# Rebalancing the two-head value mix of the L2F phase between VectorE, ScalarE and TensorE

A Trainium2 kernel in raw Bass, reviewed for correctness before it was run.

## The reference

~~~python
import numpy as np
import jax
import jax.numpy as jnp
def _softmax(x, axis=-1):
    return jax.nn.softmax(x, axis=axis)
def _gelu(x):
    return jax.nn.gelu(x, approximate=True)
def _silu(x):
    return jax.nn.silu(x)
def _sigmoid(x):
    return jax.nn.sigmoid(x)
def _layernorm(x, axis=-1, eps=1e-05):
    m = jnp.mean(x, axis=axis, keepdims=True)
    v = jnp.var(x, axis=axis, keepdims=True)
    return (x - m) / jnp.sqrt(v + eps)
def _scatter_add(tgt, idx, src, axis=0):
    return tgt.at[idx].add(src)
def _segment_sum(src, seg, n):
    return jax.ops.segment_sum(src, seg, n)
kernel_name = 'mk_gnn_preln_d4_gnn_r16_a83d61'
def setup_inputs(seed: int=0):
    np.random.seed(seed)
    _w = jnp.asarray
    def _rec_inputs():
        import jax
        import jax.numpy as jnp
        _gk = jax.random.key(seed)
        x = -0.0003713 + 1 * jax.random.normal(jax.random.fold_in(_gk, 1), (3125, 128), jnp.float32)
        src = jax.random.randint(jax.random.fold_in(_gk, 2), (50000,), 0, 3125, jnp.int32)
        dst = jax.random.randint(jax.random.fold_in(_gk, 3), (50000,), 0, 3125, jnp.int32)
        _o = jnp.argsort(dst, stable=True)
        src = src[_o]
        dst = dst[_o]
        edge_weight = jax.random.uniform(jax.random.fold_in(_gk, 12), (50000,), jnp.float32, 0.0, 0.999998)
        return (x, src, dst, edge_weight)
    x, src, dst, edge_weight = _rec_inputs()
    def _L0_gnn_setup():
        import jax, jax.numpy as jnp
        import numpy as np
        N = 6250
        E = 62500
        F_IN = 128
        F_OUT = 64
        NHOP = 2
        def _xavier(k, shape, gain=1.414):
            fan_in, fan_out = shape
            std = gain * np.sqrt(2.0 / (fan_in + fan_out))
            return (jax.random.normal(k, shape) * std).astype(jnp.float32)
        def _spmm(row, col, val, v, n):
            return jax.ops.segment_sum(val[:, None] * v[col], row, num_segments=n)
        def _adaptive_enc(y, fc, bf):
            g = jax.nn.sigmoid(y @ fc + bf)
            return jnp.where(y < 0, 0.0, y) + g * jnp.where(y > 0, 0.0, y)
        key = jax.random.key(seed)
        ks = jax.random.split(key, 8)
        x = jax.random.normal(ks[0], (N, F_IN), jnp.float32)
        edge_index = jax.random.randint(ks[1], (2, E), 0, N)
        edge_attr = jax.random.uniform(ks[2], (E,), jnp.float32)
        W0 = _xavier(ks[3], (F_IN, F_OUT))
        W1 = _xavier(ks[4], (F_IN, F_OUT))
        b0 = jnp.zeros((F_OUT,), jnp.float32)
        b1 = jnp.zeros((F_OUT,), jnp.float32)
        fc0 = _xavier(ks[5], (F_OUT, 1))
        fc1 = _xavier(ks[6], (F_OUT, 1))
        bf0 = jnp.zeros((1,), jnp.float32)
        bf1 = jnp.zeros((1,), jnp.float32)
        return dict(x=x, edge_index=edge_index, edge_attr=edge_attr, W0=W0, b0=b0, W1=W1, b1=b1, fc0=fc0, bf0=bf0, fc1=fc1, bf1=bf1)
    _L0_gnn_all = _L0_gnn_setup()
    _L0_gnn_in = {k: v for k, v in _L0_gnn_all.items() if k in ('W0', 'b0', 'W1', 'b1', 'fc0', 'bf0', 'fc1', 'bf1')}
    del _L0_gnn_all
    def _L1_gnn_setup():
        import jax, jax.numpy as jnp
        import numpy as np
        N = 2500
        E = 40000
        IN = 128
        H = 4
        C = 32
        key = jax.random.key(seed)
        ks = jax.random.split(key, 5)
        x = jax.random.normal(ks[0], (N, IN), dtype=jnp.float32)
        edge_index = jax.random.randint(ks[1], (2, E), 0, N, dtype=jnp.int64)
        W_lin = jax.random.normal(ks[2], (IN, H * C), dtype=jnp.float32) * 0.05
        b_lin = jnp.zeros((H * C,), dtype=jnp.float32)
        W_att = jax.random.normal(ks[3], (2 * H * C, H), dtype=jnp.float32) * 0.05
        b_att = jnp.zeros((H,), dtype=jnp.float32)
        return {'x': x, 'edge_index': edge_index, 'W_lin': W_lin, 'b_lin': b_lin, 'W_att': W_att, 'b_att': b_att}
    _L1_gnn_all = _L1_gnn_setup()
    _L1_gnn_in = {k: v for k, v in _L1_gnn_all.items() if k in ('W_lin', 'b_lin', 'W_att', 'b_att')}
    del _L1_gnn_all
    def _L2_gnn_setup():
        import jax, jax.numpy as jnp
        import numpy as np
        N = 625
        E = 10000
        IN = 128
        H1, C1 = (4, 128)
        H2, C2 = (2, 128)
        def transformer_conv(x, src, dst, Wq, bq, Wk, bk, Wv, bv, Ws, bs, H, C, concat):
            n = x.shape[0]
            q = (x @ Wq + bq).reshape(n, H, C)
            k = (x @ Wk + bk).reshape(n, H, C)
            v = (x @ Wv + bv).reshape(n, H, C)
            alpha = jnp.einsum('ehc,ehc->eh', q[dst], k[src]) / jnp.sqrt(jnp.float32(C))
            amax = jax.ops.segment_max(alpha, dst, num_segments=n)
            amax = jax.lax.stop_gradient(jnp.where(jnp.isfinite(amax), amax, 0.0))
            p = jnp.exp(alpha - amax[dst])
            denom = jax.ops.segment_sum(p, dst, num_segments=n) + 1e-16
            out = jax.ops.segment_sum(p[:, :, None] * v[src], dst, num_segments=n)
            out = out / denom[:, :, None]
            out = out.reshape(n, H * C) if concat else out.mean(axis=1)
            return out + x @ Ws + bs
        key = jax.random.key(seed)
        ks = jax.random.split(key, 20)
        w = lambda k, s: jax.random.normal(k, s, jnp.float32) * 0.02
        inp = {'x': jax.random.normal(ks[0], (N, IN), jnp.float32), 'edge_index': jax.random.randint(ks[1], (2, E), 0, N, jnp.int32), 'Wq1': w(ks[2], (IN, H1 * C1)), 'bq1': w(ks[3], (H1 * C1,)), 'Wk1': w(ks[4], (IN, H1 * C1)), 'bk1': w(ks[5], (H1 * C1,)), 'Wv1': w(ks[6], (IN, H1 * C1)), 'bv1': w(ks[7], (H1 * C1,)), 'Ws1': w(ks[8], (IN, H1 * C1)), 'bs1': w(ks[9], (H1 * C1,)), 'Wq2': w(ks[10], (H1 * C1, H2 * C2)), 'bq2': w(ks[11], (H2 * C2,)), 'Wk2': w(ks[12], (H1 * C1, H2 * C2)), 'bk2': w(ks[13], (H2 * C2,)), 'Wv2': w(ks[14], (H1 * C1, H2 * C2)), 'bv2': w(ks[15], (H2 * C2,)), 'Ws2': w(ks[16], (H1 * C1, C2)), 'bs2': w(ks[17], (C2,))}
        return inp
    _L2_gnn_all = _L2_gnn_setup()
    _L2_gnn_in = {k: v for k, v in _L2_gnn_all.items() if k in ('Wq1', 'bq1', 'Wk1', 'bk1', 'Wv1', 'bv1', 'Ws1', 'bs1', 'Wq2', 'bq2', 'Wk2', 'bk2', 'Wv2', 'bv2', 'Ws2', 'bs2')}
    del _L2_gnn_all
    def _L3_gnn_setup():
        import jax, jax.numpy as jnp
        import numpy as np
        N_NODES = 3125
        N_EDGES = 37500
        IN_DIM = 128
        OUT_DIM = 128
        EPS = 1e-05
        def _layernorm(x, gamma, beta):
            mu = jnp.mean(x, axis=-1, keepdims=True)
            var = jnp.mean(jnp.square(x - mu), axis=-1, keepdims=True)
            return (x - mu) * jax.lax.rsqrt(var + EPS) * gamma + beta
        key = jax.random.key(seed)
        k1, k2, k3 = jax.random.split(key, 3)
        h = jax.random.normal(k1, (N_NODES, IN_DIM), dtype=jnp.float32)
        edge_index = jax.random.randint(k2, (2, N_EDGES), 0, N_NODES, dtype=jnp.int64)
        ln_gamma = jnp.ones((IN_DIM,), dtype=jnp.float32)
        ln_beta = jnp.zeros((IN_DIM,), dtype=jnp.float32)
        W = jax.random.normal(k3, (OUT_DIM, 2 * IN_DIM), dtype=jnp.float32) * (1.0 / np.sqrt(2 * IN_DIM))
        b = jnp.zeros((OUT_DIM,), dtype=jnp.float32)
        return {'h': h, 'edge_index': edge_index, 'ln_gamma': ln_gamma, 'ln_beta': ln_beta, 'W': W, 'b': b}
    _L3_gnn_all = _L3_gnn_setup()
    _L3_gnn_in = {k: v for k, v in _L3_gnn_all.items() if k in ('ln_gamma', 'ln_beta', 'W', 'b')}
    del _L3_gnn_all
    return {'x': x, 'src': src, 'dst': dst, 'edge_weight': edge_weight, 'L0_gnn_W0': _L0_gnn_in['W0'], 'L0_gnn_b0': _L0_gnn_in['b0'], 'L0_gnn_W1': _L0_gnn_in['W1'], 'L0_gnn_b1': _L0_gnn_in['b1'], 'L0_gnn_fc0': _L0_gnn_in['fc0'], 'L0_gnn_bf0': _L0_gnn_in['bf0'], 'L0_gnn_fc1': _L0_gnn_in['fc1'], 'L0_gnn_bf1': _L0_gnn_in['bf1'], 'L1_gnn_W_lin': _L1_gnn_in['W_lin'], 'L1_gnn_b_lin': _L1_gnn_in['b_lin'], 'L1_gnn_W_att': _L1_gnn_in['W_att'], 'L1_gnn_b_att': _L1_gnn_in['b_att'], 'L2_gnn_Wq1': _L2_gnn_in['Wq1'], 'L2_gnn_bq1': _L2_gnn_in['bq1'], 'L2_gnn_Wk1': _L2_gnn_in['Wk1'], 'L2_gnn_bk1': _L2_gnn_in['bk1'], 'L2_gnn_Wv1': _L2_gnn_in['Wv1'], 'L2_gnn_bv1': _L2_gnn_in['bv1'], 'L2_gnn_Ws1': _L2_gnn_in['Ws1'], 'L2_gnn_bs1': _L2_gnn_in['bs1'], 'L2_gnn_Wq2': _L2_gnn_in['Wq2'], 'L2_gnn_bq2': _L2_gnn_in['bq2'], 'L2_gnn_Wk2': _L2_gnn_in['Wk2'], 'L2_gnn_bk2': _L2_gnn_in['bk2'], 'L2_gnn_Wv2': _L2_gnn_in['Wv2'], 'L2_gnn_bv2': _L2_gnn_in['bv2'], 'L2_gnn_Ws2': _L2_gnn_in['Ws2'], 'L2_gnn_bs2': _L2_gnn_in['bs2'], 'L3_gnn_ln_gamma': _L3_gnn_in['ln_gamma'], 'L3_gnn_ln_beta': _L3_gnn_in['ln_beta'], 'L3_gnn_W': _L3_gnn_in['W'], 'L3_gnn_b': _L3_gnn_in['b']}
def reference(x, src, dst, edge_weight, L0_gnn_W0, L0_gnn_b0, L0_gnn_W1, L0_gnn_b1, L0_gnn_fc0, L0_gnn_bf0, L0_gnn_fc1, L0_gnn_bf1, L1_gnn_W_lin, L1_gnn_b_lin, L1_gnn_W_att, L1_gnn_b_att, L2_gnn_Wq1, L2_gnn_bq1, L2_gnn_Wk1, L2_gnn_bk1, L2_gnn_Wv1, L2_gnn_bv1, L2_gnn_Ws1, L2_gnn_bs1, L2_gnn_Wq2, L2_gnn_bq2, L2_gnn_Wk2, L2_gnn_bk2, L2_gnn_Wv2, L2_gnn_bv2, L2_gnn_Ws2, L2_gnn_bs2, L3_gnn_ln_gamma, L3_gnn_ln_beta, L3_gnn_W, L3_gnn_b):
    import jax
    import jax.numpy as jnp
    def _L0_gnn_ref(x, edge_index, edge_attr, W0, b0, W1, b1, fc0, bf0, fc1, bf1):
        import jax, jax.numpy as jnp
        import numpy as np
        N = 6250
        E = 62500
        F_IN = 128
        F_OUT = 64
        NHOP = 2
        def _xavier(k, shape, gain=1.414):
            fan_in, fan_out = shape
            std = gain * np.sqrt(2.0 / (fan_in + fan_out))
            return (jax.random.normal(k, shape) * std).astype(jnp.float32)
        def _spmm(row, col, val, v, n):
            return jax.ops.segment_sum(val[:, None] * v[col], row, num_segments=n)
        def _adaptive_enc(y, fc, bf):
            g = jax.nn.sigmoid(y @ fc + bf)
            return jnp.where(y < 0, 0.0, y) + g * jnp.where(y > 0, 0.0, y)
        n = x.shape[0]
        row, col = (edge_index[0], edge_index[1])
        ones = jnp.ones((n, 1), x.dtype)
        params = [(W0, b0, fc0, bf0), (W1, b1, fc1, bf1)]
        outs = []
        for hop in range(NHOP):
            W, b, fc, bf = params[hop]
            h = x @ W
            agg, deg = (h, ones)
            for _ in range(hop + 1):
                agg = _spmm(row, col, edge_attr, agg, n)
                deg = _spmm(row, col, edge_attr, deg, n)
            safe_deg = jnp.where(deg > 0, deg, 1.0)
            y = jnp.where(deg > 0, agg / safe_deg, 0.0)
            y = y + b
            outs.append(_adaptive_enc(y, fc, bf))
        return jnp.concatenate(outs, axis=1)
    def _L1_gnn_ref(x, edge_index, W_lin, b_lin, W_att, b_att):
        import jax, jax.numpy as jnp
        import numpy as np
        N = 2500
        E = 40000
        IN = 128
        H = 4
        C = 32
        n = x.shape[0]
        row, col = (edge_index[0], edge_index[1])
        xl = x @ W_lin + b_lin
        hc = xl.shape[1]
        s_i = xl @ W_att[:hc]
        s_j = xl @ W_att[hc:]
        alpha = s_i[row] + s_j[col] + b_att
        alpha = jnp.where(alpha >= 0, alpha, 0.2 * alpha)
        amax = jax.ops.segment_max(alpha, row, num_segments=n)
        alpha = jnp.exp(alpha - amax[row])
        asum = jax.ops.segment_sum(alpha, row, num_segments=n)
        alpha = alpha / (asum[row] + 1e-16)
        xh = xl.reshape(n, H, C)
        msg = alpha[:, :, None] * xh[row]
        out = jax.ops.segment_sum(msg, col, num_segments=n)
        deg = jax.ops.segment_sum(jnp.ones((row.shape[0],), xl.dtype), col, num_segments=n)
        out = jnp.where(deg[:, None, None] > 0, out, xh)
        return out.reshape(n, H * C)
    def _L2_gnn_ref(x, edge_index, Wq1, bq1, Wk1, bk1, Wv1, bv1, Ws1, bs1, Wq2, bq2, Wk2, bk2, Wv2, bv2, Ws2, bs2):
        import jax, jax.numpy as jnp
        import numpy as np
        N = 625
        E = 10000
        IN = 128
        H1, C1 = (4, 128)
        H2, C2 = (2, 128)
        def transformer_conv(x, src, dst, Wq, bq, Wk, bk, Wv, bv, Ws, bs, H, C, concat):
            n = x.shape[0]
            q = (x @ Wq + bq).reshape(n, H, C)
            k = (x @ Wk + bk).reshape(n, H, C)
            v = (x @ Wv + bv).reshape(n, H, C)
            alpha = jnp.einsum('ehc,ehc->eh', q[dst], k[src]) / jnp.sqrt(jnp.float32(C))
            amax = jax.ops.segment_max(alpha, dst, num_segments=n)
            amax = jax.lax.stop_gradient(jnp.where(jnp.isfinite(amax), amax, 0.0))
            p = jnp.exp(alpha - amax[dst])
            denom = jax.ops.segment_sum(p, dst, num_segments=n) + 1e-16
            out = jax.ops.segment_sum(p[:, :, None] * v[src], dst, num_segments=n)
            out = out / denom[:, :, None]
            out = out.reshape(n, H * C) if concat else out.mean(axis=1)
            return out + x @ Ws + bs
        src, dst = (edge_index[0], edge_index[1])
        h = transformer_conv(x, src, dst, Wq1, bq1, Wk1, bk1, Wv1, bv1, Ws1, bs1, H1, C1, True)
        h = jax.nn.relu(h)
        out = transformer_conv(h, src, dst, Wq2, bq2, Wk2, bk2, Wv2, bv2, Ws2, bs2, H2, C2, False)
        return out
    def _L3_gnn_ref(h, edge_index, ln_gamma, ln_beta, W, b):
        import jax, jax.numpy as jnp
        import numpy as np
        N_NODES = 3125
        N_EDGES = 37500
        IN_DIM = 128
        OUT_DIM = 128
        EPS = 1e-05
        def _layernorm(x, gamma, beta):
            mu = jnp.mean(x, axis=-1, keepdims=True)
            var = jnp.mean(jnp.square(x - mu), axis=-1, keepdims=True)
            return (x - mu) * jax.lax.rsqrt(var + EPS) * gamma + beta
        src, dst = (edge_index[0], edge_index[1])
        n = h.shape[0]
        hn = _layernorm(h, ln_gamma, ln_beta)
        ones = jnp.ones((src.shape[0],), dtype=h.dtype)
        deg_out = jnp.clip(jax.ops.segment_sum(ones, src, num_segments=n), 1.0)
        deg_in = jnp.clip(jax.ops.segment_sum(ones, dst, num_segments=n), 1.0)
        inv_sqrt_out = jax.lax.rsqrt(deg_out)
        inv_sqrt_in = jax.lax.rsqrt(deg_in)
        msg_src = hn * inv_sqrt_out[:, None]
        gathered = msg_src[src]
        agg = jax.ops.segment_sum(gathered, dst, num_segments=n)
        message = agg * inv_sqrt_in[:, None]
        cat = jnp.concatenate([hn, message], axis=1)
        return cat @ W.T + b
    edge_index = jnp.stack([src, dst])
    h = jnp.maximum(_layernorm(x, axis=-1), 0.0)
    x = x + _L0_gnn_ref(h, edge_index, edge_weight, L0_gnn_W0, L0_gnn_b0, L0_gnn_W1, L0_gnn_b1, L0_gnn_fc0, L0_gnn_bf0, L0_gnn_fc1, L0_gnn_bf1)
    h = jnp.maximum(_layernorm(x, axis=-1), 0.0)
    x = x + _L1_gnn_ref(h, edge_index, L1_gnn_W_lin, L1_gnn_b_lin, L1_gnn_W_att, L1_gnn_b_att)
    h = jnp.maximum(_layernorm(x, axis=-1), 0.0)
    x = x + _L2_gnn_ref(h, edge_index, L2_gnn_Wq1, L2_gnn_bq1, L2_gnn_Wk1, L2_gnn_bk1, L2_gnn_Wv1, L2_gnn_bv1, L2_gnn_Ws1, L2_gnn_bs1, L2_gnn_Wq2, L2_gnn_bq2, L2_gnn_Wk2, L2_gnn_bk2, L2_gnn_Wv2, L2_gnn_bv2, L2_gnn_Ws2, L2_gnn_bs2)
    h = jnp.maximum(_layernorm(x, axis=-1), 0.0)
    x = x + _L3_gnn_ref(h, edge_index, L3_gnn_ln_gamma, L3_gnn_ln_beta, L3_gnn_W, L3_gnn_b)
    return x
_drawn_inputs = setup_inputs
def setup_inputs(seed=0):
    import zlib
    import numpy as np
    out = dict(_drawn_inputs(seed))
    spreads = {'L0_gnn_b0': (0.0, 0.1),
     'L0_gnn_b1': (0.0, 0.1),
     'L1_gnn_b_lin': (0.0, 0.1),
     'L1_gnn_b_att': (0.0, 0.8),
     'L3_gnn_ln_gamma': (1.0, 0.2),
     'L3_gnn_ln_beta': (0.0, 0.1),
     'L3_gnn_b': (0.0, 0.1)}
    factors = {'L1_gnn_W_att': 2.844,
     'L2_gnn_Wq1': 43.782,
     'L2_gnn_bq1': 173.056,
     'L2_gnn_Wk1': 44.572,
     'L2_gnn_bk1': 200.0,
     'L2_gnn_bv1': 8.0,
     'L2_gnn_bs1': 8.0,
     'L2_gnn_Wq2': 64.0,
     'L2_gnn_bq2': 200.0,
     'L2_gnn_Wk2': 64.0,
     'L2_gnn_bk2': 200.0,
     'L2_gnn_bv2': 5.102,
     'L2_gnn_bs2': 3.2}
    for name, (base, spread) in spreads.items():
        noise = np.random.default_rng([zlib.crc32(name.encode()), seed]).standard_normal(out[name].shape)
        drawn = base * np.exp(spread * noise) if base else spread * noise
        out[name] = jnp.asarray(drawn.astype(out[name].dtype))
    for name, factor in factors.items():
        out[name] = (out[name] * factor).astype(out[name].dtype)
    return out
~~~

## The kernel before

This version passed the check below.

Parts that the change does not touch are left out, as marked.

~~~python
import concourse.bass as bass
from concourse import mybir
from contextlib import ExitStack
class Steps:
    def __init__(self, eng, sem, i, per, first=0):
        self.eng, self.sem, self.start, self.per, self.n = eng, sem, i * per + first, per, 0
    def did(self, ins):
        self.n += 1
        ins.then_inc(self.sem, 1)
    def link(self, ins):
        self.did(ins)
        self.eng.wait_ge(self.sem, self.start + self.n)
    def end(self):
        assert self.n == self.per, (self.n, self.per)
def gnn_stack(nc, a, out):
    f32, bf16, i32 = mybir.dt.float32, mybir.dt.bfloat16, mybir.dt.int32
    ALU, ACT, AX = mybir.AluOpType, mybir.ActivationFunctionType, mybir.AxisListType.X
    ds = bass.ds
    x_in, src_in, dst_in, w_in = a["x"], a["src"], a["dst"], a["edge_weight"]
    P, F = 128, 128
    N, E = x_in.shape[0], src_in.shape[0]
    NB = -(-N // P)
    NFULL = N // P
    NREST = N - NFULL * P
    NP = NB * P
    J = 400
    HU = 8
    JE = J - HU
    JM = JE - HU
    EP = (E - P * JM) // HU
    QU = 4
    S4 = 4
    U = S4 * HU
    G = -(-(E // P + NB) // U)
    T = G * U
    TQ = T // 4
    TP = T + 1 + (P * J - E) // P
    CB = 5
    CH = NB // CB
    CN = CB * P
    BIG = float(2.0 ** 120)
    NG = J // HU
    NS = 5
    JQ = J // 4
    PER_HALF = 4
    MOVED = (G - 1) * 4 * PER_HALF
    ROUNDS_BY_DST = (JE - MOVED) // (NS * HU)
    FIRST_MOVED = JE - MOVED
    assert FIRST_MOVED == ROUNDS_BY_DST * NS * HU
    WN = 32
    PER = P // WN
    NWIN = NB * PER
    XH = -(-NB * (PER - 1) // HU)
    NX = XH * HU
    assert 0 < EP <= P and P * JM + EP * HU == E and CH * CB == NB and NG % NS == 0 and NG % 2 == 0 and G * U >= (E + NB * (P - 1)) // P
    ctx = ExitStack()
    with ctx:
        def sb(name, shape, dt=f32):
            return ctx.enter_context(nc.sbuf_tensor(name, shape, dt))
        def sem(name):
            return ctx.enter_context(nc.semaphore(name))
        def dram(name, shape, dt=f32):
            return nc.dram_tensor(name, shape, dt, kind="Internal").ap()
        RW = (3, 2)
# ... lines 65 to 88 left out
        WORK = 11264
# ... lines 90 to 129 left out
        STRIP = 512
# ... lines 131 to 188 left out
        FIRST_TILES = 6 * HU
# ... lines 190 to 212 left out
        XR = 4 * P
        MASKS = 3076
# ... lines 215 to 236 left out
        ps = ctx.enter_context(nc.psum_tensor("ps", [P, 8, 512], f32))
# ... lines 238 to 241 left out
        records_sum = ps[:, 7, 0:T]
        psum_blocks = psf[:, 0:NP].rearrange("p (b f) -> p b f", f=P)
        node1 = sb("node1", [P, NB, 16])
        node12 = sb("node12", [P, NB, 3, 4], bf16)
# ... lines 246 to 260 left out
        OVERWRITTEN = 2 * HU
# ... lines 262 to 326 left out
        NWT = 38
        block = ctx.enter_context(nc.Block())
        NLN = 9
        VAR = 6
# ... lines 331 to 342 left out
        rel_rounds = {n: r for r, n in enumerate(("L1", "L1C", "L2A", "L2D"))}
        EARLIER = {"L0h2": 1, "L3": 2, "L2D": 1}
        SHARED = {"L0h1": "sum", "L0h2": "sum", "L3": "sum", "L2A": "dot", "L2D": "dot"}
        HALVES = G * S4
        RING = {"L1C": 0, "L2A": HALVES, "L2C": 2 * HALVES, "L2D": 3 * HALVES + XH, "L2F": 4 * HALVES + XH}
        CLOSED = {"L0h1": 1, "L0h2": 2, "L1C": 3, "L2F": 4, "L3": 5}
        KEPT = {"v1": 1, "L0h1": 2, "L1C": 3, "L2C": 4}
        SCORED = {"L1": 1, "L2A": 2, "L2D": 3}
        BANKS = [range(b, min(b + 4, NB)) for b in range(0, NB, 4)]
        NBK = len(BANKS)
        TURNED = {"n0": 0, "n1": CH + 1, "n2": CH + NBK + 2, "n3": 2 * CH + NBK + 3, "n4": 3 * CH + NBK + 4}
        ROOTS = {"n0": 0, "statistics": CH}
        NORMED = {"n1": 0, "n2": NB, "n3": 2 * NB, "n3b": 3 * NB}
        VARS = {"n1": 0, "n2": 1, "n3": 2, "n3b": 3}
        HT = {"n0": 0, "n1": CH, "n2": CH + NBK, "n3b": 2 * CH + NBK, "n4": 3 * CH + NBK}
        MM = {"n0": 0, "n1": CH + 1, "n3": CH + NBK + 1, "n4": 2 * CH + NBK + 1}
        STORED = {"n0": 0, "n2": CH + 1, "n2b": 2 * CH + 2}
        FILLED = {"n2": 0, "n2b": CH, "n3": 2 * CH}
        ROWS = {"n0": 0, "n2": 16 * CH, "n2b": 32 * CH, "n3": 48 * CH}
        FREE = {"n2": 1, "n2b": 2, "n3": 3}
        ROOTD = float(F) ** -0.5
        SORTED = {"keys_ready": 1, "degrees": 2, "bases": 3, "ends": 4}
        SUMMED = {"degrees": 1, "prefix": 2, "map": 3}
        SENT = [[NG // NS - (h == NS - 1), ROUNDS_BY_DST] for h in range(NS)]
        VALUES = [sum(SENT[g]) * HU * 16 + CB * 16 for g in range(NS)]
        assert NS == CH
        HEADS = (4, 4, 2)
        def softmax_order(H):
            late = [step for h in range(H) for step in ([("merged", h)] + ([("inverse", h - 1)] if h else []))]
            return [("shifted", h) for h in range(H)] + late + [("inverse", H - 1)]
        def sm_step(n, what, h):
            return sum(len(softmax_order(H)) for H in HEADS[:n]) + softmax_order(HEADS[n]).index((what, h)) + 1
        def sm_made(n, what, h):
            return 2 * sum(HEADS[:n]) + (HEADS[n] if what == "safe" else 0) + h + 1
        def sm_turned_back(n, h, extras=False):
            return 8 + h + 1 if n == 2 else 2 * h + 1 + extras
        def q_bank(h, k):
            return ps[:, (h * HU + k) % 7, :]
        def half_no(i, h):
            return i * S4 + h
        def nth(name, i, h):
            return EARLIER.get(name, 0) * G * S4 + half_no(i, h)
        def sig(name, what):
            return ph(SHARED.get(name, name) + what)
        def credit(eng, name, what, n):
            if name not in EARLIER:
                eng.sem_inc(sig(name, what), n)
        def gathered(name, i):
            return (rounds[name] * G + i + 1) * HU * 16
        def copied(i, h):
            return (2 * (NG // 2) if h < 2 else 2 * G) * 16 + (i + 1) * 16
        def reloaded(i, h):
            return copied(G - 1, h) + (i + 1) * 16
        def extras_loaded(e):
            return reloaded(G - 1, e % S4) + (e // S4 + 1) * HU * 16
# ... lines 398 to 405 left out
        def loaded_blocks(engine, o, i, h):
            return [b for c in (0, QU) for b in nc.values_load_multi_w_load_instructions(
                blk[o][0:1, ds(i * U + h * HU + c, QU)], engines=[engine], min_val=0, max_val=NB - 1,
                skip_runtime_bounds_check_because="the sort counts block ends and takes the minimum with NB - 1")[1]]
        def tiles_of(i, h):
            return ds(i * U + h * HU, HU)
        def each_half(eng, half):
# ... lines 413 to 434 left out
        def _(sp):
# ... lines 436 to 498 left out
            def rel_rows(name, o):
# ... lines 500 to 502 left out
                with sp.Fori(0, G) as i:
                    for h in range(S4):
                        sp.wait_ge(used, rel_rounds[name] * G * S4 + half_no(i, h) + 1)
                        rows_h = relT_dram[o][tiles_of(i, h), :].rearrange("t e -> (t e)")
                        sp.dma_start(relB[:, h % 2, :], rows_h.partition_broadcast(P)).then_inc(s_relB[h % 2], 16)
                        if name == "L1":
                            dlo_h = dloT_dram[tiles_of(i, h), :].rearrange("t e -> (t e)")
                            sp.dma_start(dloB[:, h % 2, :], dlo_h.partition_broadcast(P)).then_inc(s_dloB[h % 2], 16)
            records_back(0)
# ... lines 512 to 630 left out
        def _(pool):
# ... lines 632 to 684 left out
            def gathers(name, o, table, width, landing, *ready):
# ... lines 686 to 688 left out
                def slots(i, h, again):
# ... lines 690 to 692 left out
                    nc.gpsimd.tensor_copy(idx_slot[:, h * HU:(h + 1) * HU],
                                          rec[o][:, tiles_of(i, h), 0].bitcast(i32)).then_inc(ph("indices"), 1)
                def fetch(h, ks):
                    for k in ks:
# ... lines 697 to 798 left out
        def _(dve):
            V = nc.vector
# ... lines 801 to 895 left out
            def rows_of_edges(o):
# ... lines 897 to 907 left out
                def mask(i, s):
                    g = o * NG + i * 2 + s
                    dve.wait_ge(ph("compared"), g + 1)
                    V.tensor_tensor(earlier[:, s, :].rearrange("p (k e) -> p k e", e=P), psf[:, s * 1024:s * 1024 + HU * P].rearrange("p (k e) -> p k e", e=P),
                                    lower.unsqueeze(1).to_broadcast([P, HU, P]), ALU.mult).then_inc(ph("masked"), 1)
                def then(i, s):
                    g = o * NG + i * 2 + s
# ... lines 915 to 991 left out
            def sweep_one_hots(name, o, weighted):
                def half(i, h):
                    m = nth(name, i, h)
                    dve.wait_ge(sig(name, "_product"), m + 1)
                    if weighted:
                        pair = relw[:, h % 2, :, h // 2 * 2:h // 2 * 2 + 2]
                        V.tensor_copy(pair, rec[o][:, tiles_of(i, h), 1:3]).then_inc(sig(name, "_weights"), 1)
                        dve.wait_ge(sig(name, "_weights"), m + 1)
                        for k in range(HU):
# ... lines 1001 to 1129 left out
            def scores_first(i, h):
# ... lines 1131 to 1138 left out
                V.tensor_tensor(hi, bc(dhiF[:, tiles_of(i, h)], NB),
                                bval[:, 0:NB].unsqueeze(1).to_broadcast([P, HU, NB]), ALU.is_equal).then_inc(ph("L1_high"), 1)
            def scores_then(i, h):
                s = h % 2
# ... lines 1143 to 1188 left out
            def softmax_keys(n, o, H):
                R = TQ
# ... lines 1191 to 1217 left out
            def softmax(n, H, show):
                R = TQ
# ... lines 1220 to 1318 left out
            def keep_n2(i):
# ... lines 1320 to 1323 left out
                V.tensor_tensor(node1[:, i * CB:(i + 1) * CB, 0:4], ps[:, 7, 0:CB * 4].rearrange("p (b f) -> p b f", f=4),
                                qk_rows[:, :, F].unsqueeze(1).to_broadcast([P, CB, 4]), ALU.add).then_inc(ph("n2_evac"), 1)
            statistics("n2")
            for i in range(CH):
# ... lines 1328 to 1332 left out
            def scores_l2a(i, h, nxt):
# ... lines 1334 to 1356 left out
                dve.wait_ge(sig("L2A", "_reduced"), m * HU + HU + HU)
                V.tensor_tensor(alpha[:, tiles_of(i, h), :], aS[:, sl, :], pl, ALU.add).then_inc(sig("L2A", "_scored"), 1)
            def one_hots_l2a(i, h):
                s = h % 2
# ... lines 1361 to 1376 left out
            dve.sem_inc(ph("scored"), 1)
            softmax(1, 4, False)
            def plain_one_hots(m, s, rel):
                V.tensor_tensor(in_window[:, s, :].rearrange("p (k j) -> p k j", j=WN), bc(rel, WN),
                                iota_f[:, 0:WN].unsqueeze(1).to_broadcast([P, HU, WN]), ALU.is_equal).then_inc(ph("L2C_plain"), 1)
            def weighted_one_hots(m, s, weights, to):
                dve.wait_ge(ph("L2C_plain"), m + 1)
                V.tensor_tensor(ohw[to].rearrange("p (k h j) -> p k h j", h=4, j=WN),
                                in_window[:, s, :].rearrange("p (k j) -> p k j", j=WN).unsqueeze(2).to_broadcast([P, HU, 4, WN]),
                                bc(weights, WN), ALU.mult).then_inc(ph("L2C_onehot"), 1)
            def of_tiles(i, h):
                return half_no(i, h), h % 2, rel_w[:, tiles_of(i, h)], alpha[:, tiles_of(i, h), :], h, strips_of, i * S4 * QU + h * QU
            def of_extras(e):
                at = slice(e * HU, (e + 1) * HU)
# ... lines 1391 to 1457 left out
            def scores_l2d(i, h, nxt):
# ... lines 1459 to 1476 left out
                dve.wait_ge(sig("L2D", "_reduced"), m * HU + HU + HU)
                V.tensor_copy(alpha[:, tiles_of(i, h), 0:2], aS[:, sl, 0:2]).then_inc(sig("L2D", "_scored"), 1)
            dve.wait_ge(ph("ws2_moved"), 1)
            one_hots_l2d(0, 0)
            for h in range(S4):
                scores_l2d(0, h, (0, h + 1) if h < S4 - 1 else (1, 0))
            for e in range(NB - OVERWRITTEN):
                dve.wait_ge(ph("n2b_mm"), 2 * NB + e + 1)
                V.tensor_tensor(s2[:, OVERWRITTEN + e, :], ps[:, 4 + e % 4, 0:P], bl2[:, 768:896], ALU.add).then_inc(ph("n2b_evac"), 1)
            dve.wait_ge(ph("n2b_evac"), 3 * NB - OVERWRITTEN + 2)
            softmax_keys(2, 1, 2)
            link(V.tensor_tensor(x[:, :, :], x[:, :, :], s2, ALU.add))
            link(V.tensor_scalar(sums[:, :, 3], deg[0][:, :], 1.0, None, ALU.max))
            V.tensor_scalar(deg[1][:, :], deg[1][:, :], 1.0, None, ALU.max).then_inc(ph("deg_ready"), 1)
            with dve.Fori(1, G - 1) as i:
                for h in range(S4):
                    scores_l2d(i, h, (i, h + 1) if h < S4 - 1 else (i + 1, 0))
            for h in range(S4):
                scores_l2d(G - 1, h, (G - 1, h + 1) if h < S4 - 1 else None)
            dve.wait_ge(sig("L2D", "_scored"), 2 * G * S4 + 2)
            dve.sem_inc(ph("scored"), 1)
            dve.wait_ge(ph("values_kept"), 1)
            link(V.memset(zero_f, 0.0))
            dve.sem_inc(ph("sums_zero"), 1)
            softmax(2, 2, False)
            dve.wait_ge(ph("deg_root"), 1)
            link(V.reciprocal(sums[:, :, 2], sums[:, :, 1]))
            link(V.reciprocal(sums[:, :, 3], sums[:, :, 0]))
            dve.wait_ge(ph("sm_back"), 6)
            def mix(i, h):
                s = h % 2
                m = half_no(i, h)
                v = ring256[:, h * HU:(h + 1) * HU, F:2 * F]
                V.tensor_copy(relw[:, s, :, 1:3], alpha[:, tiles_of(i, h), 0:2]).then_inc(ph("L2F_weights"), 1)
                dve.wait_ge(s_rows[h], values_reloaded(i, h))
                V.tensor_tensor(v, v, alpha[:, tiles_of(i, h), 1:2].to_broadcast([P, HU, F]), ALU.mult).then_inc(ph("L2F_mixed"), 1)
                dve.wait_ge(ph("L2F_product"), m + 1)
                one_hots(ohv[:, s * HU:(s + 1) * HU, :], 1, i, h).then_inc(ph("L2F_onehot"), 1)
                dve.wait_ge(ph("L2F_mixed"), 2 * m + 1)
                dve.wait_ge(ph("L2F_scaled"), m * HU + HU)
                V.tensor_tensor(v, v, ring256[:, h * HU:(h + 1) * HU, 0:F], ALU.add).then_inc(ph("L2F_mixed"), 1)
            each_half(dve, mix)
            dve.wait_ge(ph("closed"), CLOSED["L2F"])
            link(V.tensor_tensor(x[:, :, :], x[:, :, :], psum_blocks, ALU.add))
            dve.sem_inc(ph("node_turned"), 1)
            dve.sem_inc(ph("node_stored"), 1)
            statistics("n3")
            statistics("n3b", NORMED["n3"])
            for i in range(CH):
                part = slice(i * CB, (i + 1) * CB)
                dve.wait_ge(ph("node_normed"), NORMED["n3b"] + (i + 1) * CB)
                link(V.tensor_tensor(hn_all[:, part, :], hn_all[:, part, :], rows3[:, 0:1, :].to_broadcast([P, CB, F]), ALU.mult))
                link(V.tensor_tensor(hn_all[:, part, :], hn_all[:, part, :], rows3[:, 1:2, :].to_broadcast([P, CB, F]), ALU.add))
                dve.sem_inc(ph("n3_rows"), 1)
                link(V.tensor_tensor(msg_all[:, part, :], hn_all[:, part, :], bc(sums[:, part, 2], F), ALU.mult))
                dve.sem_inc(ph("node_filled"), 1)
            link(V.tensor_tensor(x[:, :, :], x[:, :, :], rows3[:, 2:3, :].to_broadcast([P, NB, F]), ALU.add))
            for i in range(CH):
                part = slice(i * CB, (i + 1) * CB)
                dve.wait_ge(ph("node_mm"), MM["n3"] + i + 1)
                link(V.tensor_tensor(x[:, part, :], x[:, part, :],
                                     psf[:, 1024:1024 + CN].rearrange("p (b f) -> p b f", f=F), ALU.add))
                dve.sem_inc(ph("n3_rows"), 1)
            link(V.memset(zero_b, 0.0))
            link(V.tensor_copy(iota_p, iota_f[:, :]))
            dve.sem_inc(ph("stage_free"), 1)
            dve.sem_inc(ph("sums_zero"), 1)
            sweep_one_hots("L3", 1, False)
            dve.wait_ge(ph("closed"), CLOSED["L3"])
            dve.sem_inc(ph("node_turned"), 1)
            for i in range(CH):
                part = slice(i * CB, (i + 1) * CB)
                V.tensor_tensor(acc[:, part, 0:F], psum_blocks[:, part, :], bc(sums[:, part, 3], F), ALU.mult).then_inc(ph("node_dve"), 1)
            for i in range(CH):
                part, at = slice(i * CB, (i + 1) * CB), 1024 + 2048 * (i % 2)
# ... lines 1552 to 1555 left out
        def _(act):
            A = nc.scalar
# ... lines 1558 to 1599 left out
            act.wait_ge(s_wT, 1)
            A.activation(wqT[:, :, :].rearrange("p h f -> p (h f)"), ps[:, 7, :], ACT.Copy, scale=ROOTD)
            A.activation(wkT[:, :, 0:F], ps[:, 6, :].rearrange("p (h f) -> p h f", h=4), ACT.Copy)
            A.activation(bq1T[:, :], bq1T[:, :], ACT.Copy, scale=ROOTD)
            A.activation(wlinT, ps[:, 5, 256:384], ACT.Copy)
            A.activation(w3T[:, :, :].rearrange("p a b -> p (a b)"), ps[:, 5, 0:256], ACT.Copy).then_inc(s_wTe, 1)
# ... lines 1606 to 1619 left out
            def norm(stage, i, to, what, x_):
                for b in range(i * CB, (i + 1) * CB):
                    A.activation(to[:, b, :], x_[:, b, :], what, bias=shift[:, b:b + 1], scale=inv[:, b:b + 1]).then_inc(ph("node_normed"), 1)
            root("n1")
            for i in range(CH):
# ... lines 1625 to 1635 left out
            def softmax(n, H, show, factor=1.0):
# ... lines 1637 to 1645 left out
                if not show:
                    for h in range(H):
                        act.wait_ge(ph("sm_returned"), sm_turned_back(n, h))
                        A.activation(alpha[:, :, h].rearrange("p (r q) -> p q r", q=4),
                                     ps[:, h, 0:T].rearrange("p (q r) -> p q r", q=4), ACT.Copy, scale=factor).then_inc(ph("sm_back"), 1)
                        if n == 1:
                            act.wait_ge(ph("sm_returned"), sm_turned_back(n, h, True))
# ... lines 1653 to 1685 left out
            each_half(act, sum_heads)
            softmax(1, 4, False)
            def plain_l2c(m, s, rel):
                act.wait_ge(ph("L2C_onehot"), m - 1)
                A.activation(rel_half[:, s, :], rel, ACT.Copy).then_inc(ph("L2C_rel"), 1)
                act.wait_ge(ph("L2C_rel"), m - 1)
                for k in range(HU):
                    A.activation(in_window[:, s, k * WN:(k + 1) * WN], iota_f[:, 0:WN], ACT.Square, bias=rel_half[:, s, k:k + 1],
                                 scale=-1.0).then_inc(ph("L2C_square"), 1)
                act.wait_ge(ph("L2C_square"), (m - 1) * HU)
                A.activation(in_window[:, s, :], in_window[:, s, :], ACT.Relu, bias=one_column[:, 0:1], scale=-1.0).then_inc(ph("L2C_plain"), 1)
            act.wait_ge(ph("L2C_onehot"), 2)
            for h in (2, 3):
                plain_l2c(h, h % 2, rel_w[:, tiles_of(0, h)])
            with act.Fori(1, G) as i:
                for h in range(S4):
                    plain_l2c(half_no(i, h), h % 2, rel_w[:, tiles_of(i, h)])
            for e in range(XH):
                plain_l2c(HALVES + e, e % 2, rel_x[:, e * HU:(e + 1) * HU])
            def keep_flags(i):
                act.wait_ge(ph("n2b_fl"), i + 1)
                A.activation(flT[0:12, i % 2, 0:512], ps[0:12, 1, :], ACT.Copy)
                A.activation(flT[0:12, i % 2, 512:CN], ps[0:12, 7, 0:CN - 512], ACT.Copy).then_inc(ph("n2b_flT"), 1)
            act.wait_ge(ph("kept"), KEPT["L2C"])
            keep_flags(0)
            for i in range(CH):
                for h in range(4):
                    act.wait_ge(ph("n2b_o"), i * 4 + h + 1)
                    at = 2048 - 1024 * (h % 2)
                    A.activation(acc[:, i * CB:(i + 1) * CB, h * P:(h + 1) * P], psf[:, at:at + CN].rearrange("p (b f) -> p b f", f=P),
                                 ACT.Relu, bias=bs1T[:, h:h + 1]).then_inc(ph("n2b_h1"), 1)
                if i + 1 < CH:
                    keep_flags(i + 1)
            A.activation(ws1[:, :], ws2.rearrange("p h f -> p (h f)"), ACT.Copy).then_inc(ph("ws2_moved"), 1)
            softmax_keys(2, 2)
            act.wait_ge(ph("deg_ready"), 1)
            A.activation(sums[:, :, 1], sums[:, :, 3], ACT.Sqrt)
            A.activation(sums[:, :, 0], deg[1][:, :], ACT.Sqrt).then_inc(ph("deg_root"), 1)
            softmax(2, 2, False, 0.5)
            def scale_l2f(i, h):
                s = h % 2
                m = half_no(i, h)
                act.wait_ge(ph("L2F_weights"), m + 1)
                act.wait_ge(s_rows[h], values_reloaded(i, h))
                for k in range(HU):
                    v = ring256[:, h * HU + k, 0:F]
                    A.activation(v, v, ACT.Copy, scale=relw[:, s, k, 1:2]).then_inc(ph("L2F_scaled"), 1)
            each_half(act, scale_l2f)
            root("n3")
            for i in range(CH):
                norm("n3", i, h_all, ACT.Relu, x)
            root("n3b")
            for i in range(CH):
                norm("n3b", i, hn_all, ACT.Identity, h_all)
            for i in range(CH):
                act.wait_ge(ph("node_turned"), TURNED["n3"] + i + 2)
                A.activation(h2T[:, i * CN:(i + 1) * CN], psf[:, 0:CN], ACT.Copy).then_inc(ph("node_hT"), 1)
            for i in range(CH):
                act.wait_ge(ph("node_turned"), TURNED["n4"] + i + 2)
                A.activation(h2T[:, i * CN:(i + 1) * CN], psf[:, 2048 * (i % 2):2048 * (i % 2) + CN], ACT.Copy).then_inc(ph("node_hT"), 1)
        @block.tensor
        def _(pe):
            M = nc.tensor
            def count(o):
                pe.wait_ge(ph("sort_steps"), SORTED["keys_ready"] + o * 4)
                for q in range(4):
                    last = M.transpose(ps[0:JQ, 7, q * P:(q + 1) * P], loF[o][:, q * JQ:(q + 1) * JQ], ident[:, :])
                last.then_inc(ph("keyT_turned"), 1)
                M.matmul(ps[:, 1, 0:NB], zero_s[:, :], zero_s[:, 0:NB], start=True, stop=False)
                with pe.Fori(0, NG // 2) as i:
                    for s in (0, 1):
                        pe.wait_ge(ph("tile_keys"), o * NG + i * 2 + s + 1)
                        pe.wait_ge(ph("counts_kept"), o * NG + i * 2 + s + 1)
                        for k in range(HU):
                            if o == 0:
                                low, high = tile_innermost(s)[:, :, k], high_innermost(s)[:, :, k]
                            else:
                                low, high = ohlo[:, s * HU + k, :], ohhi[:, s, k * NB:(k + 1) * NB]
                            M.matmul(ps[:, 1, 0:NB], low, high, start=False, stop=False)
                            last = M.matmul(ps[:, 4 + s, k * NB:(k + 1) * NB], low, high, start=True, stop=True)
                        last.then_inc(ph("counted"), 1)
                M.matmul(ps[:, 1, 0:NB], zero_s[:, :], zero_s[:, 0:NB], start=False, stop=True).then_inc(ph("sort_sums"), 1)
                pe.wait_ge(ph("sort_steps"), SORTED["degrees"] + o * 4)
                pe.wait_ge(ph("keyT_copied"), o + 1)
                M.matmul(ps[:, 6, 0:NB], lower, deg[o][:, :], start=True, stop=True)
                M.matmul(ps[:, 7, 0:NB], ones, deg[o][:, :], start=True, stop=True).then_inc(ph("sort_sums"), 1)
            def find(o):
# ... lines 1773 to 1781 left out
                def add_up(i, s):
# ... lines 1783 to 1786 left out
                    for k in range(HU):
                        to = ps[:, 4 + s, k * NB:(k + 1) * NB]
                        tile, part = slice(k * P, (k + 1) * P), slice(k * NB, (k + 1) * NB)
                        M.matmul(to, ohTl[:, s, tile], base_hi[:, s, part], start=True, stop=False)
                        M.matmul(to, ohTl[:, s, tile], base_lo[:, s, part], start=False, stop=False)
                        last = M.matmul(to, earlier[:, s, tile], ohhi[:, s, part], start=False, stop=True)
                    last.then_inc(ph("found"), 1)
                end = NG // 2 - 1
# ... lines 1795 to 1805 left out
            def open_sums(banks, zero_b=zero_b):
                for bank in range(banks):
                    w = 512 if bank < 6 else 2 * P
                    M.matmul(ps[:, bank, 0:w], zero_b[:, 0:P], zero_b[:, 0:w], start=True, stop=False)
            def close_sums(banks, zero_b=zero_b):
                for bank in range(banks):
                    last = M.matmul(ps[:, bank, 0:1], zero_b[:, 0:P], zero_b[:, 0:1], start=False, stop=True)
                return last
            def sweep_sums(name, o, width, degrees=False):
                product = sig(name, "_product")
                credit(pe, name, "_product", S4)
                open_sums(7)
                def half(i, h):
                    blocks = loaded_blocks(mybir.EngineType.PE, o, i, h)
                    pe.wait_ge(sig(name, "_onehot"), nth(name, i, h) + 1)
                    pe.wait_ge(s_gath[h], gathered(name, i))
                    for k in range(HU):
                        b = blocks[k]
                        s = h * HU + k
                        if degrees:
                            M.matmul(weights_sum[:, ds(b, 1)], oh[:, s, :], one_column[:, :], start=False, stop=False)
                        ins = M.matmul(psum_blocks[:, ds(b, 1), 0:width], oh[:, s, :], ring[:, h * HU + k, 0:width].unsqueeze(1),
                                       start=False, stop=False)
                    ins.then_inc(product, 1)
                    if name == "L0h2" and not (isinstance(i, int) and i == 0):
                        add_records(i, h)
                if name == "L0h2":
                    pe.sem_inc(ph("records_added"), PER_HALF)
                    M.matmul(records_sum, zero_b[:, 0:P], zero_b[:, 0:T], start=True, stop=False)
                    but_first(pe, half)
                    M.matmul(records_sum[:, 0:1], zero_b[:, 0:P], zero_b[:, 0:1], start=False, stop=True)
                else:
                    each_half(pe, half)
                close_sums(7).then_inc(ph("closed"), 1)
            def add_records(i, h):
                for k in range(PER_HALF):
                    pe.wait_ge(ph("moved_onehot"), (half_no(i, h) - S4) * PER_HALF + k + 1)
                    M.matmul(records_sum, row_oh[:, k, :], column_oh[:, k, :], start=False, stop=False).then_inc(ph("records_added"), 1)
            pe.wait_ge(s_cst, 10)
            pe.sem_inc(ph("counted"), 2)
# ... lines 1846 to 1993 left out
            softmax(0, 4, True)
            def look_up(name, i, h, blocks, one_hots):
                pe.wait_ge(ph("rel_used"), rel_rounds[name] * G * S4 + half_no(i, h) + 3)
                pe.wait_ge(ph(name + "_read"), half_no(i, h) + 1)
                table = node12[:, :, :, :].rearrange("p b c f -> p b (c f)")
                for k in range(HU):
                    last = M.matmul(ps[:, 7, k * 12:(k + 1) * 12].unsqueeze(1), one_hots[:, h % 2, k * P:(k + 1) * P],
                                    table[:, ds(blocks[k], 1), :], start=True, stop=True)
                last.then_inc(sig(name, "_looked"), 1)
            def blocks_of(o, i, h):
# ... lines 2004 to 2014 left out
            def sums_c(i, h):
                m = half_no(i, h)
                blocks = blocks_of(1, i, h)
                pe.wait_ge(ph("L1C_onehot"), m + 1)
                pe.wait_ge(ph("L1C_dve"), m * 5 + 5)
                for k in range(HU):
                    last = M.matmul(psum_blocks[:, ds(blocks[k], 1), :], oh[:, (h % 2) * HU + k, :],
                                    ring140[:, h * HU + k, 0:F].unsqueeze(1), start=False, stop=False)
                last.then_inc(ph("L1C_product"), 1)
                pe.wait_ge(ph("L1C_product"), m + 3)
# ... lines 2025 to 2052 left out
            def queries_l2a(i, h):
                s = h % 2
                m = half_no(i, h)
                blocks = blocks_of(1, i, h)
                pe.wait_ge(ph("rel_used"), rel_rounds["L2A"] * G * S4 + m + 3)
                for k in range(HU):
# ... lines 2059 to 2061 left out
                    pe.wait_ge(sig("L2A", "_multiplied"), m * HU + k + (5 if h * HU + k < 4 else 2))
                    M.matmul(q_bank(h, k).unsqueeze(1), ohT[:, s, k * P:(k + 1) * P], big[:, ds(blocks[k], 1), :],
                             start=True, stop=True).then_inc(sig("L2A", "_q"), 1)
                look_up("L2A", i, h, blocks, ohTq)
            softmax_keys(1, 4)
            each_half(pe, queries_l2a)
            softmax(1, 4, False)
            pe.wait_ge(ph("extras_back"), 4)
            pe.sem_inc(ph("L2C_added"), HU)
# ... lines 2071 to 2119 left out
            def queries_l2d(i, h):
                s = h % 2
                m = nth("L2D", i, h)
                blocks = blocks_of(1, i, h)
                pe.wait_ge(ph("rel_used"), rel_rounds["L2D"] * G * S4 + half_no(i, h) + 3)
                for k in range(HU):
                    pe.wait_ge(sig("L2D", "_reduced"), m * HU + k + HU - 3)
                    last = M.matmul(ps[:, k % 4, 0:256].unsqueeze(1), ohT[:, s, k * P:(k + 1) * P], q2[:, ds(blocks[k], 1), :],
                                    start=True, stop=True)
                    last.then_inc(sig("L2D", "_q"), 1)
                pe.wait_ge(sig("L2D", "_q"), m * HU + HU)
                pe.sem_inc(sig("L2D", "_looked"), 1)
            for h in range(S4):
                queries_l2d(0, h)
            pe.wait_ge(ph("ws2_moved"), 1)
            for e in range(NB - OVERWRITTEN):
                if e >= 4:
                    pe.wait_ge(ph("n2b_evac"), 2 * NB + 2 + e - 3)
                by_heads(OVERWRITTEN + e, ps[:, 4 + e % 4, 0:P], lambda h: ws1[:, h * P:(h + 1) * P]).then_inc(ph("n2b_mm"), 1)
            pe.wait_ge(ph("n2b_evac"), 3 * NB - OVERWRITTEN + 2)
            softmax_keys(2, 2)
            with pe.Fori(1, G) as i:
                for h in range(S4):
                    queries_l2d(i, h)
            softmax(2, 2, False)
            pe.wait_ge(ph("sums_zero"), 3)
            pe.wait_ge(ph("sm_back"), 6)
            pe.sem_inc(ph("L2F_product"), 2)
            open_sums(7, zero_f)
            def sums_f(i, h):
                m = half_no(i, h)
                blocks = blocks_of(1, i, h)
                pe.wait_ge(ph("L2F_onehot"), m + 1)
                pe.wait_ge(ph("L2F_mixed"), 2 * m + 2)
                for k in range(HU):
                    last = M.matmul(psum_blocks[:, ds(blocks[k], 1), :], ohv[:, (h % 2) * HU + k, :],
                                    ring256[:, h * HU + k, F:2 * F].unsqueeze(1), start=False, stop=False)
                last.then_inc(ph("L2F_product"), 1)
                pe.wait_ge(ph("L2F_product"), m + 3)
                pe.sem_inc(ph("ring_free"), 1)
            each_half(pe, sums_f)
            close_sums(7, zero_f).then_inc(ph("closed"), 1)
            for i in range(CH):
                pe.wait_ge(ph("n3_rows"), i + 1)
                turn_h("n3b", i, hn_all)
                pe.wait_ge(ph("node_hT"), HT["n3b"] + i + 1)
                if i:
                    pe.wait_ge(ph("n3_rows"), CH + i)
                by_block(w3T[:, 0, :], h2T[:, i * CN:(i + 1) * CN]).then_inc(ph("node_mm"), 1)
            pe.wait_ge(ph("sums_zero"), 4)
            sweep_sums("L3", 1, F)
            def turn_sums(i):
                pe.wait_ge(ph("node_dve"), DONE["n4"] + (2 if i == 0 else CH))
                if i >= 2:
                    pe.wait_ge(ph("node_hT"), HT["n4"] + i - 1)
                for b in range(CB):
                    at = 2048 * (i % 2) + b * P
                    last = M.transpose(psf[:, at:at + P], acc[:, i * CB + b, 0:F], ident[:, :])
                last.then_inc(ph("node_turned"), 1)
            def times_w3(i):
                pe.wait_ge(ph("node_hT"), HT["n4"] + i + 1)
                if i >= 2:
                    pe.wait_ge(ph("node_dve"), DONE["n4"] + CH + i - 1)
                for b in range(CB):
# ... lines 2184 to 2191 left out
_INS = ['x', 'src', 'dst', 'edge_weight', 'L0_gnn_W0', 'L0_gnn_b0', 'L0_gnn_W1', 'L0_gnn_b1', 'L0_gnn_fc0', 'L0_gnn_bf0', 'L0_gnn_fc1', 'L0_gnn_bf1', 'L1_gnn_W_lin', 'L1_gnn_b_lin', 'L1_gnn_W_att', 'L1_gnn_b_att', 'L2_gnn_Wq1', 'L2_gnn_bq1', 'L2_gnn_Wk1', 'L2_gnn_bk1', 'L2_gnn_Wv1', 'L2_gnn_bv1', 'L2_gnn_Ws1', 'L2_gnn_bs1', 'L2_gnn_Wq2', 'L2_gnn_bq2', 'L2_gnn_Wk2', 'L2_gnn_bk2', 'L2_gnn_Wv2', 'L2_gnn_bv2', 'L2_gnn_Ws2', 'L2_gnn_bs2', 'L3_gnn_ln_gamma', 'L3_gnn_ln_beta', 'L3_gnn_W', 'L3_gnn_b']
def kernel(**inputs):
# ... lines 2194 to 2196 left out
    from concourse.bass_utils import run_bass_kernel_spmd as _run
    nc = _bacc.Bacc("TRN2", target_bir_lowering=False, num_devices=1)
    arrays, args = {}, {}
    for name in _INS:
        v = _np.ascontiguousarray(inputs[name])
        arrays[f"in_{name}_dram"] = v
        args[name] = nc.dram_tensor(f"in_{name}_dram", v.shape, _mybir.dt.from_np(v.dtype), kind="ExternalInput").ap()
    out = nc.dram_tensor("out_0_dram", inputs["x"].shape, _mybir.dt.float32, kind="ExternalOutput").ap()
# ... lines 2205 to 2208 left out
~~~

## The change

The L2F phase weights two heads of each reloaded value row and sums them into node blocks. VectorE used to multiply head 1 and add head 0 for all eight tiles of a half; it now does so for only the first `MIXED` = 6 tiles. For the other two, ScalarE scales both heads and TensorE accumulates them with two matmuls into the same PSUM block. ScalarE takes its weights directly from `alpha`, which removes the `relw` copy and the `L2F_weights` handshake from VectorE's loop.

~~~diff
--- before.py
+++ after.py
@@ -366,8 +366,10 @@
         SENT = [[NG // NS - (h == NS - 1), ROUNDS_BY_DST] for h in range(NS)]
         VALUES = [sum(SENT[g]) * HU * 16 + CB * 16 for g in range(NS)]
         assert NS == CH
         HEADS = (4, 4, 2)
+        MIXED = HU - 2
+        SCALED = 2 * HU - MIXED
         def softmax_order(H):
             late = [step for h in range(H) for step in ([("merged", h)] + ([("inverse", h - 1)] if h else []))]
             return [("shifted", h) for h in range(H)] + late + [("inverse", H - 1)]
         def sm_step(n, what, h):
@@ -1505,17 +1507,16 @@
             dve.wait_ge(ph("sm_back"), 6)
             def mix(i, h):
                 s = h % 2
                 m = half_no(i, h)
-                v = ring256[:, h * HU:(h + 1) * HU, F:2 * F]
-                V.tensor_copy(relw[:, s, :, 1:3], alpha[:, tiles_of(i, h), 0:2]).then_inc(ph("L2F_weights"), 1)
+                v = ring256[:, h * HU:h * HU + MIXED, F:2 * F]
                 dve.wait_ge(s_rows[h], values_reloaded(i, h))
-                V.tensor_tensor(v, v, alpha[:, tiles_of(i, h), 1:2].to_broadcast([P, HU, F]), ALU.mult).then_inc(ph("L2F_mixed"), 1)
+                V.tensor_tensor(v, v, alpha[:, ds(i * U + h * HU, MIXED), 1:2].to_broadcast([P, MIXED, F]), ALU.mult).then_inc(ph("L2F_mixed"), 1)
                 dve.wait_ge(ph("L2F_product"), m + 1)
                 one_hots(ohv[:, s * HU:(s + 1) * HU, :], 1, i, h).then_inc(ph("L2F_onehot"), 1)
                 dve.wait_ge(ph("L2F_mixed"), 2 * m + 1)
-                dve.wait_ge(ph("L2F_scaled"), m * HU + HU)
-                V.tensor_tensor(v, v, ring256[:, h * HU:(h + 1) * HU, 0:F], ALU.add).then_inc(ph("L2F_mixed"), 1)
+                dve.wait_ge(ph("L2F_scaled"), m * SCALED + MIXED)
+                V.tensor_tensor(v, v, ring256[:, h * HU:h * HU + MIXED, 0:F], ALU.add).then_inc(ph("L2F_mixed"), 1)
             each_half(dve, mix)
             dve.wait_ge(ph("closed"), CLOSED["L2F"])
             link(V.tensor_tensor(x[:, :, :], x[:, :, :], psum_blocks, ALU.add))
             dve.sem_inc(ph("node_turned"), 1)
@@ -1722,15 +1723,14 @@
             A.activation(sums[:, :, 1], sums[:, :, 3], ACT.Sqrt)
             A.activation(sums[:, :, 0], deg[1][:, :], ACT.Sqrt).then_inc(ph("deg_root"), 1)
             softmax(2, 2, False, 0.5)
             def scale_l2f(i, h):
-                s = h % 2
-                m = half_no(i, h)
-                act.wait_ge(ph("L2F_weights"), m + 1)
                 act.wait_ge(s_rows[h], values_reloaded(i, h))
                 for k in range(HU):
-                    v = ring256[:, h * HU + k, 0:F]
-                    A.activation(v, v, ACT.Copy, scale=relw[:, s, k, 1:2]).then_inc(ph("L2F_scaled"), 1)
+                    for head in range(1 if k < MIXED else 2):
+                        v = ring256[:, h * HU + k, head * F:(head + 1) * F]
+                        weight = alpha[:, ds(i * U + h * HU + k, 1), head]
+                        A.activation(v, v, ACT.Copy, scale=weight).then_inc(ph("L2F_scaled"), 1)
             each_half(act, scale_l2f)
             root("n3")
             for i in range(CH):
                 norm("n3", i, h_all, ACT.Relu, x)
@@ -2151,10 +2151,13 @@
                 blocks = blocks_of(1, i, h)
                 pe.wait_ge(ph("L2F_onehot"), m + 1)
                 pe.wait_ge(ph("L2F_mixed"), 2 * m + 2)
                 for k in range(HU):
-                    last = M.matmul(psum_blocks[:, ds(blocks[k], 1), :], ohv[:, (h % 2) * HU + k, :],
-                                    ring256[:, h * HU + k, F:2 * F].unsqueeze(1), start=False, stop=False)
+                    if k == MIXED:
+                        pe.wait_ge(ph("L2F_scaled"), (m + 1) * SCALED)
+                    for head in ((1,) if k < MIXED else (0, 1)):
+                        last = M.matmul(psum_blocks[:, ds(blocks[k], 1), :], ohv[:, (h % 2) * HU + k, :],
+                                        ring256[:, h * HU + k, head * F:(head + 1) * F].unsqueeze(1), start=False, stop=False)
                 last.then_inc(ph("L2F_product"), 1)
                 pe.wait_ge(ph("L2F_product"), m + 3)
                 pe.sem_inc(ph("ring_free"), 1)
             each_half(pe, sums_f)
~~~

## The check

The check is the build for the chip, then a run in the instruction-level simulator with its race detector on. The run must end, and the outputs must be finite and agree with the reference within bounds. The ways it can end:

A. it passes
B. a data race: two accesses to the same memory (SBUF, PSUM or DRAM) that nothing orders, a PSUM bank conflict among them
C. a semaphore race: a wait that different increments can meet, or an increment or clear that is not ordered with a wait and can change what the wait sees
D. deadlock or hang: instructions wait on each other for ever, whether the build finds the cycle, the simulator stops, or the run times out
E. NaN or inf turns up in an output or on the way
F. wrong values: finite, but they differ from the reference by more than the check allows
G. a read of memory that was never written or still holds another tile's data, or an access out of bounds
H. the build refuses the kernel: no space, an operand or instruction that the hardware rules do not allow, or a check of the builder such as low-precision accumulation
I. the chip stops the program with an error

## The review, before the run

**Counts.** `MIXED` = 6 and `SCALED` = 16 - 6 = 10. ScalarE issues 6·1 + 2·2 = 10 increments of `L2F_scaled` per half, in order of k.
- VectorE waits for `m * SCALED + MIXED`. That covers head 0 of tiles 0 to 5 of half m, exactly what its add reads.
- TensorE waits for `(m + 1) * SCALED` at `k == MIXED`, before it reads either head of tiles 6 and 7.
- `L2F_mixed` still gets two increments per half, and the waits for 2m+1 and 2m+2 fit.
- G = 13 and S4 = 4 give 52 halves, so the final count is 520. Only ScalarE increments `L2F_scaled`, so no wait can be met by a foreign increment.

**Ring reuse.** `ring_free` still follows `pe.wait_ge(ph("L2F_product"), m + 3)`, and the increment sits on the last matmul, k = 7, head 1. By then TensorE has waited for VectorE's add and for all ten ScalarE writes. A reload cannot overtake a reader or an in-place scale. ScalarE and VectorE both wait on `s_rows[h]` before touching the rows. Safe.

**Deadlock.** ScalarE no longer waits for VectorE. It waits only for the reload, which depends on the slot's earlier use being finished (by TensorE from trip 1 on). There is no new cycle.

**PSUM.** Every matmul uses `start=False` inside the group opened by `open_sums(7, zero_f)`. A second matmul to the same block accumulates. TensorE waits for `sm_back` 6 before opening the banks, as before. Safe.

**Shapes and numerics.** `alpha[:, ds(i * U + h * HU + k, 1), head]` is [P, 1], and the tensor operand with `MIXED` matches its broadcast. Tiles 6 and 7 add their heads in PSUM, which is mathematically the same sum.

**`alpha` on ScalarE: least trusted.** The writer is ScalarE's own `softmax(2, 2, False, 0.5)`, through `A.activation(alpha[:, :, h]...).then_inc(ph("sm_back"), 1)`. The old consumer chain was:
1. VectorE waited `dve.wait_ge(ph("sm_back"), 6)`.
2. VectorE copied to `relw` and incremented `L2F_weights`.
3. ScalarE waited for `L2F_weights`.

That chain also ordered ScalarE's weight reads behind its own softmax writes. The change deletes it and puts no `act.wait_ge(ph("sm_back"), 6)` in its place.

The first `scale_l2f` activation reads `alpha[:, 0, 0]` as its `scale`, two ScalarE instructions after the write of head 0. After the softmax call, the only wait before that read is `s_rows[h]`, a reload of value rows. The visible code gives that DMA no dependence on `sm_back`. `RING["L2F"]` suggests that the first four halves are gated by ring slots freed in L2D, so the loads can land while the softmax still runs. From trip 1 on, the reload follows `ring_free`, which TensorE gives after its own `sm_back` wait. The exposed reads are therefore those of trip 0.

Program order on ScalarE is not enough. The Trainium skill's page "VectorE: DVE Perf Modes" reports that a ScalarE accumulator output used as the next operation's `scale` is read stale when no semaphore intervenes. The kernel itself keeps this rule: `plain_l2c` increments `L2C_rel` and waits for it before using `rel_half` as a bias, and VectorE uses `link` in many places. A wait at the end of the omitted softmax lines could close the gap, but the old code had no need of one.

**Register-held scalar pointer.** Both `relw` and `rel_half` were filled from dynamic slices before use as scalar operands. Here `scale` itself has a register offset. The builder may refuse that, though no line shown forbids it. If `alpha` is not fp32, the scale's dtype is a further question.

**WAR on `alpha`.** Later writers come behind `closed`, which follows TensorE's last `L2F_scaled` wait. Safe.

Chances: A 0.26, B 0.48, C 0.02, D 0.02, E 0.01, F 0.03, G 0.01, H 0.16, I 0.01.

Forecast: B

## The result

The version failed with a data race.

~~~text
RaceCondition: Single-core race (core 0)
READ(alpha) without proper synchronization with prior op WRITE(alpha) which is Activation instruction #1855, but this READ is only synchronized with Activation instructions through #1854.
Prior Instruction I-13340 : ACT Activation wait:S[sm_returned]>=9 out=[dt.float32@alpha_set:[[1664, 128], [4, 4], [16, 104]]] in=[dt.float32@ps_set:[[4096, 128], [1, 416]], 0, 0.5, 0] func=ActivationFunctionType.Copy  update:S[sm_back]++1
Current Instruction I-13363 : ACT Activation out=[dt.float32@work_set:[[11264, 128], [1, 128]]] in=[dt.float32@work_set:[[11264, 128], [1, 128]], 0, dt.float32@alpha_set:R[Activation_tmp_13361][[1664, 128], [4, 1]], 0] func=ActivationFunctionType.Copy  update:S[L2F_scaled]++1
~~~

## The repair

A later version passed the same check. Against the failing version:

~~~diff
--- before.py
+++ after.py
@@ -1724,18 +1724,19 @@
             A.activation(sums[:, :, 0], deg[1][:, :], ACT.Sqrt).then_inc(ph("deg_root"), 1)
             softmax(2, 2, False, 0.5)
             def scale_l2f(i, h):
                 act.wait_ge(s_rows[h], values_reloaded(i, h))
                 for k in range(HU):
                     for head in range(1 if k < MIXED else 2):
                         v = ring256[:, h * HU + k, head * F:(head + 1) * F]
                         weight = alpha[:, ds(i * U + h * HU + k, 1), head]
                         A.activation(v, v, ACT.Copy, scale=weight).then_inc(ph("L2F_scaled"), 1)
+            act.wait_ge(ph("sm_back"), 6)
             each_half(act, scale_l2f)
             root("n3")
             for i in range(CH):
                 norm("n3", i, h_all, ACT.Relu, x)
             root("n3b")
             for i in range(CH):
                 norm("n3b", i, hn_all, ACT.Identity, h_all)
             for i in range(CH):
                 act.wait_ge(ph("node_turned"), TURNED["n3"] + i + 2)
~~~

## Why

**The fault.** In the failing version ScalarE reads its weights straight from `alpha`:

`weight = alpha[:, ds(i * U + h * HU + k, 1), head]`

`A.activation(v, v, ACT.Copy, scale=weight).then_inc(ph("L2F_scaled"), 1)`

Those weights are written by the same engine in `softmax(2, 2, False, 0.5)`. Per head, it copies part of a PSUM bank into `alpha[:, :, h]` and increments `sm_back`. After the softmax call, the only wait before the read in the printed ScalarE code is `act.wait_ge(s_rows[h], values_reloaded(i, h))`. That wait is about reloaded value rows and says nothing about `alpha`.

**How the version before was ordered.** VectorE waited `dve.wait_ge(ph("sm_back"), 6)`, copied the weights into `relw` and incremented `L2F_weights`. ScalarE waited `act.wait_ge(ph("L2F_weights"), m + 1)` and read `relw`. The handshake guarded `relw`, and it also placed ScalarE's loop behind the completion of ScalarE's own softmax writes. The change removed the copy, the increment and the wait together, and added a direct read of `alpha` with nothing in their place. VectorE and TensorE kept their own waits for 6.

**How the message follows.** The prior instruction waits for `sm_returned` at 9 and has the scale 0.5. `sm_turned_back(2, h)` is 8 + h + 1, so 9 belongs to h = 0 of the last softmax. The instruction is therefore the write of head 0, and it carries `update:S[sm_back]++1`.

The current instruction updates `L2F_scaled`, works in place on 128 columns of `work_set`, and takes its scale from `alpha_set` through a register. It is one of the new weight reads. The detector says that the read is synchronized with Activation instructions only through #1854, and the write is #1855. Being on the same engine, in program order, does not count as synchronization for these two Activation instructions, and no wait between the two, on `sm_returned` for head 1 or on `s_rows`, brought anything that covers #1855.

**The repair.** It is one line, placed before the loop: `act.wait_ge(ph("sm_back"), 6)`. The printed increments of `sm_back` are four in `softmax(1, 4, False)` and two in the last softmax, since a call with `show` true skips the branch. Unless a left-out line also increments it, 6 is reached only when both heads of the last softmax are written.

The increment is attached to the writing activation, so the wait orders the read behind a completed write. This is a cure and not a way of quieting the check. One wait serves every trip as far as the code shows: nothing printed writes `alpha` between that softmax and the end of the loop. It cannot deadlock by itself, because ScalarE has already issued all six increments before it reaches the wait.

The repair left the rest of the change alone: the 6 and 2 split, `SCALED`, the extra matmuls and the register-held scale. That version passed, so none of those fails the check. The failing message itself shows the scale built as `R[Activation_tmp_13361]`, so the builder takes that form.

**Not settled.** The message does not print the loop trip or the half. It does not say which event gave the synchronization through #1854. No run shows whether the values would have come out wrong.

## On a chip

Possibly: the Trainium skill's page "VectorE: DVE Perf Modes" reports stale reads on trn2 when a ScalarE accumulator output is the next operation's `scale` with no semaphore, so a weight could be read before it has landed. The match is not exact, because `alpha` is an ordinary output and in the printed code the write of head 1 lies between, and the page says that one intervening DVE operation removed the effect. Nothing shown measures this sequence on a chip.

## The review in hindsight

The review forecast B and named the racing pair. The deciding step was to ask what the deleted handshake had been ordering besides its own buffer: "That chain also ordered ScalarE's weight reads behind its own softmax writes." It then looked for a replacement, found no `act.wait_ge(ph("sm_back"), 6)`, and named the very line that the repair added. It also refused to let program order on one engine close the question, supporting this with a skill page and with the kernel's own `L2C_rel` wait.

Its count of ten `L2F_scaled` increments per half stands; the repaired version kept that arithmetic and passed. The worry about a register-held scale was open from the code shown, and the message closed it.

One small flaw is that the cited measurement is for an accumulator output used by the very next operation. The review applied it without noting that it had itself counted the read as two instructions after the write.

## What to carry to other kernels

When a change deletes a staging copy and its handshake, list everything the handshake ordered, not just the buffer it was named for. For a consumer that now reads the source directly, look for the wait that orders it behind the source's writer. That holds when writer and reader are on the same engine: this race detector reported an Activation reading what an earlier Activation wrote, with no wait on that write's own increment between. Check that the wait proves the producing instruction complete (here by a counter which that instruction itself increments), that its value cannot be reached before the last write that is read, and whether the buffer is rewritten inside the loop.
